# A change to a kernel

A Trainium2 kernel in raw Bass. Each change is traced through the code before it is run; then its result is given, and at the end why.

## The inputs

The reference program's inputs, by name, type and shape:

~~~text
x: float32 [2, 64, 1024]
ctx_4096: float32 [2, 1024, 1024]
L0_xattn_x1_scale: float32 [1]
L0_xattn_x1_zp: float32 [1]
L0_xattn_x2_scale: float32 [1]
L0_xattn_x2_zp: float32 [1]
L0_attn_in_proj_w: float32 [18560, 1024]
L0_attn_conv_w: float32 [10240, 1, 4]
L0_attn_conv_b: float32 [10240]
L0_attn_dt_bias: float32 [128]
L0_attn_A_log: float32 [128]
L0_attn_D: float32 [128]
L0_attn_norm_w: float32 [8192]
L0_attn_out_proj_w: float32 [1024, 8192]
L0_ffn_base_W: float32 [1024, 1024]
L0_ffn_router_W: float32 [8, 1024]
L0_ffn_lora_A: float32 [8, 1024, 16]
L0_ffn_lora_B: float32 [8, 16, 1024]
L1_xattn_W_lin1: float32 [128, 512]
L1_xattn_b_lin1: float32 [128]
L1_xattn_W_lin2: float32 [128, 512]
L1_xattn_b_lin2: float32 [128]
L1_xattn_W_conv1: float32 [64, 128]
L1_xattn_W_conv2: float32 [128, 128]
L1_xattn_W_conv3: float32 [64, 256]
L1_attn_weight: float32 [1024, 1024]
L1_attn_mask: int32 [1024, 1024]
L1_ffn_w12: float32 [2048, 1024]
L1_ffn_b12: float32 [2048]
L1_ffn_w3: float32 [1024, 1024]
L1_ffn_b3: float32 [1024]
~~~

## The kernel

This version passes the check below. Parts that the changes do not touch are left out, as marked.

~~~python
from contextlib import ExitStack
import concourse.bass as bass
from concourse import mybir
F32 = mybir.dt.float32
F16 = mybir.dt.float16
BF16 = mybir.dt.bfloat16
I32 = mybir.dt.int32
ALU = mybir.AluOpType
ACT = mybir.ActivationFunctionType
AX = mybir.AxisListType.X
P = 128
B, L, D = 2, 64, 1024
T = B * L
KC = D // P
HALF = 512
# ... lines 16 to 20 left out
NH, HD, NG, NS, CK = 128, 64, 8, 128, 4
# ... lines 22 to 27 left out
N = 1024
C = 64
NM = 4
WIN = 10
NHEAD = 4
CH = C // NHEAD
NT = N // P
BITS = 10
def fcopy(ap, dims, offset=0):
    return bass.AP(tensor=ap.tensor, offset=ap.offset + offset, ap=[list(ap.ap[0])] + [list(d) for d in dims])
class Kit:
# ... lines 39 to 42 left out
    def sem(self, name):
        return self.ctx.enter_context(self.nc.semaphore(name))
# ... lines 45 to 54 left out
def norm_vector(nc, v, k, n):
# ... lines 56 to 60 left out
    for i in range(2):
        cols = slice(i * HALF, (i + 1) * HALF)
        nc.vector.tensor_scalar(k.h[:, cols], k.x[:, cols], k.mv[:, 0:1], k.rstd[:, 0:1], ALU.subtract, ALU.mult).then_inc(n.stat, 1)
# ... lines 64 to 78 left out
def norm_copy_scalar(nc, act, k, n, banks=(0, 1)):
    act.wait_ge(n.turned, n.turns(1))
    nc.scalar.copy(k.hT[:, 0:4, :], k.ps[:, banks[0], :].rearrange("p (c t) -> p c t", t=P)).then_inc(n.copied, 1)
# ... lines 82 to 84 left out
def stage_quantised_product(nc, k, dr):
    CHUNKS, BUFS, KPC = 8, 8, 2
    with ExitStack() as ctx:
# ... lines 88 to 94 left out
        sc = k.sb("scales", [P, 4], F32, ctx)
# ... lines 96 to 101 left out
        s_x, s_sc, s_co = k.sem("q_x_in"), k.sem("q_scales_in"), k.sem("q_coords_in")
# ... lines 103 to 113 left out
        def _(sp):
            sp.dma_start(k.x[:, :], dr["x"]).then_inc(s_x, 16)
            for i, name in enumerate(("L0_xattn_x1_scale", "L0_xattn_x1_zp", "L0_xattn_x2_scale", "L0_xattn_x2_zp")):
                sp.dma_start(sc[:, i:i + 1], dr[name].partition_broadcast(P)).then_inc(s_sc, 16)
# ... lines 118 to 133 left out
        def _(pool):
            nc.gpsimd.memset(k.ident[:, :], 0.0).then_inc(s_const0, 1)
# ... lines 136 to 148 left out
        def _(v):
# ... lines 150 to 153 left out
            v.wait_ge(s_sc, 64)
            nc.vector.reciprocal(rec[:, 0:1], sc[:, 0:1]).then_inc(s_prm, 1)
            nc.vector.reciprocal(rec[:, 1:2], sc[:, 2:3]).then_inc(s_prm, 1)
            for i in range(2):
                nc.vector.tensor_scalar(off[:, i:i + 1], sc[:, 2 * i + 1:2 * i + 2], -1.0, QMID, ALU.mult, ALU.add).then_inc(s_prm, 1)
            nc.vector.tensor_tensor(s12[:, :], sc[:, 0:1], sc[:, 2:3], ALU.mult).then_inc(s_prm, 1)
            v.wait_ge(n.stat, n.stats(6))
            v.wait_ge(s_prm, 5)
            nc.vector.tensor_scalar(q1f, k.h[:, :], rec[:, 0:1], sc[:, 1:2], ALU.mult, ALU.add).then_inc(s_q1, 1)
# ... lines 163 to 165 left out
            nc.vector.tensor_scalar(q1[:, :], q1f, ROUND, ROUND + QMID, ALU.add, ALU.subtract).then_inc(s_q1, 1)
# ... lines 167 to 177 left out
            nc.vector.tensor_copy(k.coord[:, :], k.ps[:, 7, 0:B * 3 * NT]).then_inc(k.coord_ready, 1)
            for c in range(CHUNKS):
# ... lines 180 to 184 left out
                nc.vector.tensor_scalar(q2[:, b, kc:kc + KPC, :], buf, ROUND, ROUND + QMID, ALU.add, ALU.subtract).then_inc(s_q2, 1)
            v.wait_ge(s_mm, 1)
            v.wait_ge(s_q1, 9)
            for h in range(2):
                cols = slice(h * HALF, (h + 1) * HALF)
# ... lines 190 to 192 left out
            for h in range(2):
                cols = slice(h * HALF, (h + 1) * HALF)
# ... lines 195 to 201 left out
        def _(act):
# ... lines 203 to 206 left out
            for c in range(CHUNKS):
                if c == 2:
# ... lines 209 to 211 left out
                    for b in range(B):
                        nc.scalar.copy(q1z[:, b, :, b * L:(b + 1) * L], turned[:, :, b * L:(b + 1) * L]).then_inc(s_q1z, 1)
                buf = cbuf[c % BUFS]
                act.wait_ge(s_ctx[c % BUFS], 16 * (c // BUFS + 1))
                nc.scalar.activation(buf, buf, ACT.Identity, bias=sc[:, 3:4], scale=rec[:, 1:2]).then_inc(s_aff, 1)
        @block.tensor
        def _(pe):
            pe.wait_ge(s_const, 3)
            pe.wait_ge(s_co, 32)
            nc.tensor.transpose(k.ps[:, 7, 0:B * 3 * NT], crow[:, :], k.ident[0:B * 3 * NT, 0:B * 3 * NT]).then_inc(s_ct, 1)
# ... lines 222 to 242 left out
class SortKeys:
# ... lines 244 to 249 left out
    def link(self, ins):
        self.done += 1
        ins.then_inc(self.s_key, 1)
# ... lines 253 to 273 left out
        for var, order in enumerate(((0, 1, 2), (1, 0, 2))):
# ... lines 275 to 277 left out
    def transform(self, bits):
        vec, link = self.nc.vector, self.link
        X = [self.flat(1, i) for i in range(3)]
# ... lines 281 to 292 left out
    def finish(self):
        vec, w, link = self.nc.vector, self.w, self.link
        X = [self.flat(1, i) for i in range(3)]
# ... lines 296 to 317 left out
        vec.transpose(w.rows[:, :], self.k.keys[:, :]).then_inc(self.s_key, 1)
# ... lines 319 to 321 left out
def stage_mixer(nc, k, dr):
    TP = L + CK - 1
    NPAR = CK + 3
    G0 = 5
    with ExitStack() as ctx:
# ... lines 327 to 355 left out
        w.rows = sb("w_rows", [P, NM * B * NT])
        sem = lambda name: k.sem(f"m_{name}")
# ... lines 358 to 373 left out
        ps = k.ps
# ... lines 375 to 378 left out
        def _(sp):
# ... lines 380 to 382 left out
            def load_xg(g, q, first):
# ... lines 384 to 388 left out
                src = dr["w_in"][bass.ds(blk, 4)] if not first else dr["w_in"][blk:blk + 4]
                sp.dma_start(chunk(q), src.rearrange("j p c -> p j c")).then_inc(k.ring_in[q], 16)
            def load_out(g, h, first):
# ... lines 392 to 397 left out
                src = dr["w_out"][blk:blk + 4] if first else dr["w_out"][bass.ds(blk, 4)]
                sp.dma_start(chunk(4 + h), src.rearrange("j p c -> p j c")).then_inc(k.ring_in[4 + h], 16)
# ... lines 400 to 419 left out
            sp.dma_start(k.ring[:, 0:KC, :], dr["base_w"]).then_inc(k.moe_in, 16)
            sp.dma_start(k.ring[:, 8:10, :].rearrange("p a c -> p (a c)")[:, 0:KC * (ER + NE)], dr["lora_a_router"]).then_inc(k.moe_in, 16)
            sp.dma_start(k.ring[:, 10, :], dr["lora_b"]).then_inc(k.moe_in, 16)
        @block.tensor
        def _(pe):
            norm_tensor(nc, pe, k, n)
            pe.wait_ge(n.copied, n.copies)
            def project(weights, q, blocks):
                bank = q % 2
# ... lines 429 to 442 left out
            nc.tensor.transpose(ps[:, 2, P:2 * P], dta[:, :], k.ident[:, :]).then_inc(s_dtt, 1)
# ... lines 444 to 467 left out
            def group(g, first, final=False):
# ... lines 469 to 501 left out
                for h in range(GH):
                    for b in range(B):
                        rows = slice(b * L, (b + 1) * L)
# ... lines 505 to 518 left out
        def _(act):
# ... lines 520 to 528 left out
            def pad(bank, half):
                for b in range(B):
                    ins = nc.scalar.copy(xpad[:, 4 * half:4 * half + 4, b, CK - 1:TP],
                                         ps[:, bank, :].rearrange("p (j t) -> p j t", t=T)[:, :, b * L:(b + 1) * L])
                ins.then_inc(s_evac, 1)
# ... lines 534 to 554 left out
            def group(g, first, final=False):
# ... lines 556 to 574 left out
                for h in range(2):
# ... lines 576 to 578 left out
                    for j in range(4 * h, 4 * h + 4):
                        ins = nc.scalar.mul((xc if final else yn)[:, j, :], y[:, j, :], parg[:, j, CK + 2:CK + 3])
                    ins.then_inc(s_yn, 1)
# ... lines 582 to 589 left out
        def _(v):
# ... lines 591 to 619 left out
            def convolve(half, params, c):
                for i in range(CK):
# ... lines 622 to 624 left out
                    for j in range(4):
                        src, dst = xpad[:, 4 * half + j, :, tap:tap + L], xc[:, 4 * half + j, :].rearrange("p (b l) -> p b l", b=B)
                        if i == 0:
                            ins = vec.tensor_scalar(dst, src, params(j, tap), params(j, CK), ALU.mult, ALU.add)
                        else:
                            ins = vec.scalar_tensor_tensor(out=dst, in0=src, scalar=params(j, tap), in1=dst, op0=ALU.mult, op1=ALU.add)
                        ins.then_inc(s_cv, 1)
# ... lines 632 to 643 left out
            def rank(g):
                vec.tensor_copy(kcol[:, :], k.keys[:, bass.ds(g * NT, NT)]).then_inc(s_rk, 1)
# ... lines 646 to 659 left out
                vec.tensor_reduce(k.rank[:, bass.ds(g * NT, NT)], racc[:, :, :], AX, ALU.add).then_inc(s_rk, 1)
# ... lines 661 to 666 left out
            def after_out(g, bank=6):
# ... lines 668 to 671 left out
                for c in range(2):
                    cols = slice(c * HALF, (c + 1) * HALF)
                    vec.scalar_tensor_tensor(out=k.x[:, cols], in0=ps[:, bank + c, :], scalar=grs[:, 0:1], in1=k.x[:, cols],
                                             op0=ALU.mult, op1=ALU.add).then_inc(s_xup, 1)
            def group(g, first, final=False):
                if not first:
                    v.wait_ge(s_yn, 2 * g)
                vec.tensor_copy(parg[:, :, :].rearrange("p j c -> p (j c)"), par[:, bass.ds(g, 1), :].rearrange("p a c -> p (a c)")).then_inc(s_pg, 1)
# ... lines 680 to 693 left out
                vec.tensor_tensor(MT[:, :, :], decay[:, :, :], fcopy(gm[:, bass.ds(g, 1), :], [[0, GH], [1, L]]), ALU.mult).then_inc(s_M, 1)
# ... lines 695 to 698 left out
                for h in range(2):
                    v.wait_ge(s_xT, 2 * g + h + 1)
                    vec.tensor_tensor(xs[:, h * HALF:(h + 1) * HALF].rearrange("p (a d) -> p a d", d=HD),
                                      ps[:, 2 + h, :].rearrange("p (a d) -> p a d", d=HD),
                                      fcopy(dt_tok[:, bass.ds(g * GH + 8 * h, 8)], [[1, 8], [0, HD]]), ALU.mult).then_inc(s_xs, 1)
# ... lines 704 to 729 left out
        def _(pool):
            gp = nc.gpsimd
            gp.memset(tri_le[:, :], 1.0).then_inc(s_const0, 1)
            gp.memset(tri_gt[:, :], 0.0).then_inc(s_const0, 1)
            gp.memset(tri_s[:, :], 1.0).then_inc(s_const0, 1)
            gp.memset(ones[:, :], 1.0).then_inc(s_const, 1)
            gp.memset(xpad[:, :, :, :], 0.0).then_inc(s_const, 1)
# ... lines 737 to 740 left out
            for b in range(B):
                rows, cols = slice(b * L, (b + 1) * L), slice(b * L, (b + 1) * L)
# ... lines 743 to 745 left out
                gp.memset(tri_gt[rows, cols], 1.0).then_inc(s_const, 1)
# ... lines 747 to 750 left out
            def scaled_steps(g, first):
# ... lines 752 to 755 left out
                gp.tensor_tensor(seg_rhs[:, :, :], fcopy(adt_tok[:, bass.ds(g * GH, GH)], [[1, GH], [0, L]]),
                                 fcopy(tri_le[:, :], [[0, GH], [1, L]]), ALU.mult).then_inc(s_rhs, 1)
            def load_keys(g, first):
# ... lines 759 to 762 left out
                pool.dma_start(krow[:, :], bass.AP(tensor=row.tensor, offset=row.offset, ap=[[0, P], [1, N]])).then_inc(s_krow, 16)
                pool.dma_start(mchunk[:, :], dr["mask_t"][bass.ds(g * P, P), :]).then_inc(s_mch, 16)
            def gated(g, first):
                for h in range(2):
# ... lines 767 to 770 left out
                    gp.tensor_tensor(half(y), half(z), half(sgate), ALU.mult).then_inc(s_y, 1)
                pool.wait_ge(s_ysq, g + 1)
                for i, n in enumerate((4, 2, 1)):
# ... lines 774 to 776 left out
                    gp.tensor_tensor(flat(0), flat(0), flat(n), ALU.add).then_inc(s_sq, 1)
            pool.wait_ge(s_ext, 2)
            gp.partition_all_reduce(w.allmax[:, :], w.ext[:, :], P, bass.bass_isa.ReduceOp.max).then_inc(s_allmax, 1)
# ... lines 780 to 785 left out
            for q in range(4):
                pool.dma_start(bass.AP(tensor=keyd.tensor, offset=keyd.offset + q * row, ap=[[P, row], [row * P, 2], [1, row]]),
                               w.rows[q * row:(q + 1) * row, :].rearrange("c (a p) -> c a p", a=2)).then_inc(s_kd, 16)
# ... lines 789 to 799 left out
def stage_lora_experts(nc, k, dr):
    SCALING = 2.0
    with ExitStack() as ctx:
        sb = lambda name, shape, dt=F32: k.sb(name, shape, dt, ctx)
        prob, nmax, esum, ersum = sb("prob", [P, NE]), sb("nmax", [P, 1]), sb("esum", [P, 1]), sb("ersum", [P, 1])
        gt, eq, before = sb("gt", [P, NE, NE]), sb("eq", [P, NE, NE]), sb("before", [P, NE, NE])
        place, wsel = sb("place", [P, NE]), sb("wsel", [P, NE])
        mid, midT = sb("mid", [P, ER]), sb("midT", [P, T])
        sem = lambda name: k.sem(f"e_{name}")
# ... lines 809 to 811 left out
        ps = k.ps
# ... lines 813 to 818 left out
        def _(pe):
# ... lines 820 to 831 left out
            nc.tensor.transpose(ps[:, 5, 0:P], mid[:, :], k.ident[:, :]).then_inc(s_mt, 1)
            pe.wait_ge(s_mc, 1)
            for c in range(2):
                nc.tensor.matmul(ps[:, 3 + c, :], midT[:, :], k.ring[:, 10, c * HALF:(c + 1) * HALF], start=False, stop=True).then_inc(s_out, 1)
            hold_clock(nc, k, 7, 2 * HOLD)
        @block.scalar
        def _(act):
# ... lines 839 to 843 left out
            nc.scalar.copy(midT[:, :], ps[:, 5, 0:P]).then_inc(s_mc, 1)
            load_root(nc, k)
        @block.vector
        def _(v):
# ... lines 848 to 851 left out
            def link(ins):
                done[0] += 1
                ins.then_inc(s_r, 1)
# ... lines 855 to 877 left out
            vec.tensor_tensor(mid[:, :].rearrange("p (e r) -> p e r", e=NE), ps[:, 2, 0:ER].rearrange("p (e r) -> p e r", e=NE),
                              fcopy(wsel[:, :], [[1, NE], [0, RANK]]), ALU.mult).then_inc(s_r, 1)
            one_hots(range(4, PERMS))
            for c in range(2):
                cols = slice(c * HALF, (c + 1) * HALF)
                v.wait_ge(s_out, c + 1)
                vec.tensor_tensor(k.x[:, cols], ps[:, 3 + c, :], k.x[:, cols], ALU.add).then_inc(s_x, 1)
# ... lines 885 to 892 left out
def stage_sparse_linear_and_ffn(nc, k, dr, out):
    MB = D // P
    with ExitStack() as ctx:
# ... lines 896 to 900 left out
        sem = lambda name: k.sem(f"f_{name}")
# ... lines 902 to 905 left out
        ps = k.ps
        block = ctx.enter_context(nc.Block())
        @block.sync
        def _(sp):
# ... lines 910 to 916 left out
            for c in range(2):
                sp.wait_ge(s_fin, c + 1)
                sp.dma_start(out.rearrange("b l d -> (b l) d")[:, c * HALF:(c + 1) * HALF], k.x[:, c * HALF:(c + 1) * HALF]).then_inc(s_store, 16)
# ... lines 920 to 969 left out
        def _(v):
            norm_vector(nc, v, k, n5)
            norm_copy_vector(nc, v, k, n5)
            for c in range(2):
                cols = slice(c * HALF, (c + 1) * HALF)
                v.wait_ge(s_sp, c + 1)
                nc.vector.tensor_tensor(k.x[:, cols], ps[:, 2 + c, :], k.x[:, cols], ALU.add).then_inc(s_x, 1)
# ... lines 977 to 986 left out
            for c in range(2):
                cols = slice(c * HALF, (c + 1) * HALF)
                v.wait_ge(s_out, c + 1)
                nc.vector.tensor_tensor(k.x[:, cols], ps[:, 6 + c, :], k.x[:, cols], ALU.add).then_inc(s_fin, 1)
STEP, TRIO = 24, 3
STEPS = -(-N // STEP)
LEAD = WIN // 2
ROWS = TRIO * WIN
COLS = STEP * WIN
LASTN = N - LEAD - (STEPS - 1) * STEP + LEAD
REG = LASTN - LEAD
# ... lines 998 to 1000 left out
PERMS = 10
PRODUCTS = NM * B * NT
PHASES = 4
FIRST = 2 * PHASES
LAST = 3
TURN_LAG, PV_LAG, LINEAR_LAG, REDUCE_LAG = 2, 4, 5, 6
SCALE = 256.0
# ... lines 1008 to 1014 stand in the diff
def perm_buffer(layer, j):
    return (j if layer == 1 else PRODUCTS - 1 - j) % PERMS
class CloudConstants:
    def __init__(self, k):
        self.iota = k.sb("iota", [P, N], F16)
        self.X = [k.sb(f"X{u}", [P, 4, STEP // TRIO * 32], F16) for u in range(2)]
# ... lines 1021 to 1023 left out
        self.f16 = k.sb("f16", [P, N + STEP], F16)
        self.WC = [k.sb("WC1", [P, 3, P], BF16), k.sb("WC2", [P, 2, P], BF16)]
        self.lin_n, self.lin_c = k.sb("lin_n", [P, 2, 2, P], F32), k.sb("lin_c", [P, 2, NM, P], F32)
        self.conv, self.blin = k.sb("conv_t", [P, 2, P], F32), k.sb("b_lin", [P, 2, 1], F32)
        self.filled, self.shaped = k.sem("c_filled"), k.sem("c_shaped")
def cloud_constants(nc, pool, k, c):
    gp = nc.gpsimd
    for whole in (c.X[0], c.X[1], c.PP[0], c.PP[1], c.conv_d, c.blocks, c.f16, c.WC[0], c.WC[1]):
        gp.memset(whole[(slice(None),) * len(whole.shape)], 0.0).then_inc(c.filled, 1)
    gp.memset(c.rows_u[:, :], 1.0).then_inc(c.filled, 1)
    gp.memset(c.cols_v[:, :, :], -FAR).then_inc(c.filled, 1)
    gp.iota(c.iota[:, :], [[1, N]], base=0, channel_multiplier=0, allow_small_or_imprecise_dtypes=True).then_inc(c.filled, 1)
    pool.wait_ge(c.filled, 12)
    for q in range(4):
        gp.memset(c.blocks[32 * q:32 * q + 32, 32 * q:32 * q + 32], 1.0).then_inc(c.filled, 1)
    pool.wait_ge(c.filled, 16)
    made = 0
    for r in range(2):
        half = slice(r * C, (r + 1) * C)
        for m, cnt, value in ((c.rows_u[half, :].rearrange("p (s i) -> p s i", i=32), 4, 1.0), (c.cols_v[half, :, :], SLOTS, FAR)):
            gp.affine_select(out=m, in_=m, compare_op=ALU.is_ge, fill=0.0, base=0, pattern=[[0, cnt], [1, m.shape[2]]],
                             channel_multiplier=-WIN).then_inc(c.shaped, 1)
            pool.wait_ge(c.shaped, made + 1)
            gp.affine_select(out=m, in_=m, compare_op=ALU.is_ge, fill=0.0, base=WIN - 1, pattern=[[0, cnt], [-1, m.shape[2]]],
                             channel_multiplier=WIN).then_inc(c.shaped, 1)
            pool.wait_ge(c.shaped, made + 2)
            gp.affine_select(out=m, in_=m, compare_op=ALU.is_ge, fill=value, base=30, pattern=[[0, cnt], [0, m.shape[2]]],
                             channel_multiplier=-1).then_inc(c.shaped, 1)
            pool.wait_ge(c.shaped, made + 3)
            gp.affine_select(out=m, in_=m, compare_op=ALU.is_ge, fill=0.0, base=31, pattern=[[0, cnt], [0, m.shape[2]]],
# ... lines 1054 to 1056 left out
class Cloud:
    def __init__(self, k, ctx):
        sb = lambda name, shape, dt=F32: k.sb(name, shape, dt, ctx)
        made = k.cloud
        self.iota, self.X, self.PP, self.rows_u, self.cols_v = made.iota, made.X, made.PP, made.rows_u, made.cols_v
        self.conv_d, self.blocks, self.f16, self.WC = made.conv_d, made.blocks, made.f16, made.WC
        slots = lambda first, count: k.ring[:, first:first + count, :].rearrange("p a n -> p (a n)")
        self.perm = k.perm
# ... lines 1065 to 1070 stand in the diff
        self.fTr = k.ring[:, 0:4, :]
        self.S = [sb(f"S{u}", [P, 2 * SLOTS, ROWS]) for u in range(2)]
        self.mx = [sb(f"mx{u}", [P, 2 * SLOTS]) for u in range(2)]
        self.den = [sb(f"den{u}", [P, 2 * SLOTS]) for u in range(2)]
        self.PT = [sb(f"PT{u}", [P, 4, 2 * SLOTS, 32, 2], F16) for u in range(2)]
        self.PC = [sb(f"P_turned{u}", [P, 2 * SLOTS, 32, 2], F16) for u in range(2)]
        self.XR = [x.rearrange("p (s d) -> p s d", s=SLOTS) for x in (slots(7 + u // 2, 1).bitcast(F16)[:, u % 2 * N:(u % 2 + 1) * N] for u in range(PHASES))]
        self.OT = [sb(f"OT{u}", [P, 2, B, COLS]) for u in range(2)]
        self.step_sems = [k.sem(f"c_{i}") for i in ("X", "scores", "max", "shifted", "exp", "den", "P", "P_high", "P_low", "P_turned",
# ... lines 1080 to 1087 stand in the diff
        self.conv_2, self.flag = sb("conv3_last", [P, C]), sb("block_flags", [P, KC * 32])
        self.conv3_in = k.sem("conv3_in")
        self.WN = sb("WN", [P, 2, B, P])
        self.wparts, self.wrest = sb("WC_parts", [P, 3, P], BF16), sb("WC_rest", [P, P])
def stage_cloud_layer(nc, k, dr, c, layer):
    O = C * layer
    nb = 1 if layer == 1 else B
    with ExitStack() as ctx:
        sem = lambda name: k.sem(f"c{layer}_{name}")
# ... lines 1097 to 1109 stand in the diff
        def placed(it, ph):
            before = (layer - 1) * (STEPS - STEPS // 2 if ph % 2 == 0 else STEPS // 2)
            return it * 32 + 64 * before + (64 if ph % 2 == 0 else 32)
        s_end, s_std = sem("end"), sem("std")
        if layer == 1:
# ... lines 1115 to 1119 left out
        turns = n.turns if n else lambda count: count
        WC = c.WC[layer - 1]
        src = k.h if layer == 1 else c.f1
        ps = k.ps
        xt = [ps[:, bank, :].bitcast(F16) for bank in XT_BANK]
        block = ctx.enter_context(nc.Block())
        def walk(eng, body):
            for it in range(FIRST):
                body(it, lambda lag, it=it: (it - lag, (it - lag) % PHASES))
            with eng.Fori(FIRST // PHASES, (STEPS - LAST) // PHASES) as four:
# ... lines 1130 to 1135 left out
        after = lambda it, lag: not isinstance(it, int) or it >= lag
        @block.sync
        def _(sp):
            if layer == 1:
                for u in range(2):
                    sp.dma_start(c.PT[u][:, :, :, :, :].rearrange("p q s i w -> p q (s i w)"), fcopy(c.X[u][:, 0, :], [[0, 4], [1, N]])).then_inc(s_zero, 16)
            if layer == 1:
                sp.dma_start(c.conv_2[:, :], dr["conv3_last"]).then_inc(c.conv3_in, 16)
                for b in range(B):
                    rows = slice(b * C, (b + 1) * C)
                    sp.dma_start(c.conv_d[rows, :, rows], dr["conv3_diag"]).then_inc(c.conv3_in, 16)
            if layer == 1:
# ... lines 1148 to 1162 stand in the diff
                u = ph % 2
                sp.wait_ge(s_turned, t0 + it + 1)
                if draining(it):
                    sp.wait_ge(s_PV, t0 + it - 1)
                for q in range(4):
                    quad = slice(32 * q, 32 * q + 32)
# ... lines 1169 to 1171 left out
        def _(pe):
            hold_clock(nc, k, 5, HOLD)
            def weight_products():
# ... lines 1175 to 1178 left out
                for m in range(NM):
                    nc.tensor.matmul(ps[:, 6, 2 * O:3 * O], lin_c[:, m, :], conv[:, 0:O], start=m == 0, stop=m == NM - 1)
                nc.tensor.matmul(ps[:, 6, 3 * P:3 * P + 1], conv[:, :], blin[:, :], start=True, stop=True).then_inc(s_wp, 1)
# ... lines 1182 to 1184 left out
            if layer == 1:
                norm_tensor(nc, pe, k, n)
            else:
                for i in halves:
                    for j in range(4):
# ... lines 1190 to 1220 stand in the diff
            else:
                pe.wait_ge(s_both, 16 * 2 * B)
            def scores(it, ph):
                if not inside(it):
                    return
                pe.wait_ge(s_X, t0 + it + 1)
                if after(it, 1):
                    pe.wait_ge(s_sub, t0 + it)
                X = c.X[ph % 2]
                for r in range(2):
                    half = slice(r * C, (r + 1) * C)
                    nc.tensor.matmul(ps[:, S_BANK + r, 0:COLS], c.rows_u[half, :], c.cols_v[half, :, :].rearrange("p s i -> p (s i)"),
                                     start=True, stop=False)
                for slot in range(SLOTS):
                    ab, G = slot // 2, slot % 2
                    for q in range(4):
                        at = (G * 4 + q) * 32
                        for r in range(2):
                            half = slice(r * C, (r + 1) * C)
                            mm = nc.tensor.matmul(ps[32 * q:32 * q + 32, S_BANK + r, slot * ROWS:(slot + 1) * ROWS], X[half, ab, at:at + 32],
                                                  X[half, ab, at:at + ROWS], start=False, stop=slot == SLOTS - 1)
                mm.then_inc(s_S, 1)
            def rows(it, ph):
                if not inside(it):
# ... lines 1245 to 1252 stand in the diff
                mm.then_inc(s_xt, 1)
            def weighted_rows(it, ph):
                if not inside(it):
                    return
                pe.wait_ge(s_PT[ph % 2], placed(it, ph))
# ... lines 1258 to 1261 left out
                for slot in range(SLOTS):
                    at = slot % 4 * 4 * ROWS
                    for part in range(2):
                        for r in range(2):
                            half = slice(r * C, (r + 1) * C)
                            mm = nc.tensor.matmul(ps[half, O_BANK + slot // 4, at:at + 4 * ROWS], XR[:, slot, half], PT[:, :, r * SLOTS + slot, 0:ROWS, part],
                                                  start=part == 0, stop=part == 1)
                mm.then_inc(s_PV, 1)
            def linear(it, ph):
# ... lines 1271 to 1276 left out
                if layer == 1:
                    centre = fcopy(c.f16[:, bass.ds(it * STEP + LEAD, STEP)], [[1, STEP], [0, WIN]])
                else:
                    centre = fcopy(c.both[:, 0, bass.ds(it * STEP + LEAD, STEP)], [[N + STEP, B], [1, STEP], [0, WIN]])
# ... lines 1281 to 1290 left out
            def step(it, lagged):
                scores(*lagged(0))
                rows(*lagged(0))
# ... lines 1294 to 1298 left out
            if layer == 2:
                pe.wait_ge(c.conv3_in, 16 * (1 + B))
                pe.wait_ge(s_sub, t0 + STEPS)
                for half in range(2):
                    cols = slice(half * HALF, (half + 1) * HALF)
                    nc.tensor.matmul(ps[:, half, :], c.conv_d[:, 0, :], k.h[:, cols], start=True, stop=False)
                    mm = nc.tensor.matmul(ps[:, half, :], c.conv_d[:, 1, :], c.f1[:, cols], start=False, stop=False)
# ... lines 1306 to 1309 left out
        def _(act):
            sc = nc.scalar
            if layer == 1:
                norm_scalar(nc, act, k, n)
            for made, half in enumerate(halves):
                act.wait_ge(s_turn, turns(made + 1))
                sc.mul(c.spl[:, 0, 4 * half:4 * half + 4, :], ps[:, half, :].rearrange("p (c t) -> p c t", t=P), SCALE).then_inc(s_spl, 1)
            if n:
# ... lines 1318 to 1334 stand in the diff
                act.wait_ge(s_PV, t0 + it + 1)
                if after(it, 2):
                    act.wait_ge(s_H, t0 + it - 1)
                sc.copy(c.OT[ph % 2][:, :, :, :].rearrange("p a b n -> p a (b n)"), ps[:, O_BANK:O_BANK + 2, 0:2 * COLS]).then_inc(s_O, 1)
            def copy_rows(it, ph):
# ... lines 1340 to 1342 left out
                sc.copy(c.XR[ph][:, :, :].rearrange("p s d -> p (s d)"), xt[ph % 2]).then_inc(s_XR, 1)
            def high_part(it, ph):
# ... lines 1345 to 1349 left out
                sc.copy(c.PP[ph % 2][:, :, 0:ROWS, 0], c.S[ph % 2][:, :, :]).then_inc(s_hi, 1)
            def exponentials(it, ph):
# ... lines 1352 to 1355 left out
                sc.activation(S, S, ACT.Exp, scale=float((NM * CH) ** -0.5)).then_inc(s_E, 1)
# ... lines 1357 to 1362 left out
            for b in range(nb):
                act.wait_ge(s_end, nb)
                sc.activation(c.stdb[:, b:b + 1], c.mvb[:, b, 1:2], ACT.Sqrt, bias=k.eps[:, 0:1]).then_inc(s_std, 1)
        @block.vector
        def _(v):
# ... lines 1368 to 1370 left out
            def second_part(at, whole, first, made):
                v.wait_ge(s_spl, spl0 + made)
                vec.scalar_tensor_tensor(out=at, in0=whole, scalar=SCALE, in1=first, op0=ALU.mult, op1=ALU.subtract).then_inc(s_wc, 1)
            def weights():
                v.wait_ge(s_wp, wp0 + 1)
                for b in range(B):
                    at = b * C if layer == 1 else 0
                    vec.tensor_copy(c.WN[:, :, b, at:at + O], ps[:, 6, 0:2 * O].rearrange("p (a o) -> p a o", a=2)).then_inc(s_wc, 1)
                vec.tensor_copy(c.cb[:, :], ps[:, 6, 3 * P:3 * P + 1]).then_inc(s_wc, 1)
                rest = ps[:, 6, 2 * O:3 * O]
                for s in range(3):
                    if s:
                        v.wait_ge(s_wc, wc0 + 2 + B + 2 * s)
                        vec.tensor_tensor(c.wrest[:, 0:O], rest, c.wparts[:, s - 1, 0:O], ALU.subtract).then_inc(s_wc, 1)
                        rest = c.wrest[:, 0:O]
                        v.wait_ge(s_wc, wc0 + 3 + B + 2 * s)
                    vec.tensor_copy(c.wparts[:, s, 0:O], rest).then_inc(s_wc, 1)
                v.wait_ge(s_wc, wc0 + 2 + B + 1 + 5)
                for b in range(B):
                    rows = slice(b * C, (b + 1) * C)
                    if layer == 1:
                        vec.tensor_copy(WC[rows, :, b * C:(b + 1) * C], c.wparts[rows, :, 0:O]).then_inc(s_wc, 1)
                    else:
                        vec.tensor_copy(WC[rows, 0:2 - b, :], c.wparts[rows, b:3:2, 0:O]).then_inc(s_wc, 1)
            for made, half in enumerate(halves):
# ... lines 1396 to 1402 stand in the diff
                    weights()
                if layer == 1 and j == 4 * NT:
# ... lines 1405 to 1411 stand in the diff
                for i in range(LEAD):
                    vec.tensor_copy(c.pre[:, :, i, 0:i + LEAD + 1], c.fsT[:, :, 0:i + LEAD + 1]).then_inc(s_fs, 1)
                    if i < LEAD - 1:
                        vec.tensor_copy(c.pre[:, :, i, i + LEAD + 1:WIN], ends(i + LEAD, [[0, WIN - i - LEAD - 1]])).then_inc(s_fs, 1)
            def reduce(it, ph):
# ... lines 1417 to 1420 left out
                cols = LASTN * WIN if last else COLS
                raw = c.f1[:, None, :] if layer == 1 else c.f2[:, :, :]
                H = ps[:, H_BANK + ph % 2, 0:nb * COLS].rearrange("p (b n) -> p b n", b=nb)
                for b in range(nb):
                    st = c.stats[:, b, it, :] if isinstance(it, int) else c.stats[:, b, bass.ds(it, 1), :].rearrange("p a s -> p (a s)")
                    vec.bn_stats(st, H[:, b, 0:cols])
                win = H.rearrange("p b (n j) -> p b n j", j=WIN)
                if last:
                    vec.tensor_reduce(raw[:, :, N - REG:N], win[:, :, 0:REG, :], AX, ALU.max)
                    ins = vec.tensor_reduce(raw[:, :, 0:LEAD], win[:, :, REG:LASTN, :], AX, ALU.max)
                else:
                    ins = vec.tensor_reduce(raw[:, :, bass.ds(it * STEP + LEAD, STEP)], win, AX, ALU.max)
                ins.then_inc(s_red, 1)
            def shift(it, ph):
# ... lines 1435 to 1444 left out
                vec.tensor_tensor(S[:, :, :].rearrange("p (r s) i -> p r s i", r=2), scores,
                                  fcopy(c.mx[u][:, :], [[SLOTS, 2], [1, SLOTS], [0, ROWS]]), ALU.subtract).then_inc(s_sub, 1)
# ... lines 1447 to 1476 left out
            vec.tensor_scalar(c.shift[:, 0:nb], c.mvb[:, 0:nb, 0], c.cb[:, 0:1], c.cb[:, 0:1], ALU.add, ALU.subtract).then_inc(s_end, 1)
# ... lines 1478 to 1481 left out
            for b in range(nb):
                vec.tensor_scalar(raws[b], raws[b], c.shift[:, b:b + 1], c.rsb[:, b:b + 1], ALU.subtract, ALU.mult).then_inc(s_end, 1)
            for b in range(nb):
                v.wait_ge(s_end, nb + 3 + b)
                vec.scalar_tensor_tensor(out=raws[b], in0=raws[b], scalar=0.2, in1=raws[b], op0=ALU.mult, op1=ALU.max).then_inc(s_end, 1)
            v.wait_ge(s_end, 3 * nb + 2)
        @block.gpsimd
        def _(pool):
# ... lines 1490 to 1504 stand in the diff
                u = ph % 2
                if after(it, 2):
                    pool.wait_ge(s_xt, t0 + it - 1)
                start, point, trio = [[c.W, 4], [1, WIN]], [[N, 4], [0, WIN]], lambda dims, cnt, step: [dims[0], [TRIO * step, cnt], [step, TRIO], dims[1]]
# ... lines 1509 to 1515 stand in the diff
                ins = gp.tensor_tensor(fcopy(c.X[u][:, 0, 0:1], full(cnt)),
                                       fcopy(c.fsT[:, 0, bass.ds(it * STEP, 1)], trio(start, cnt, 1)),
                                       fcopy(c.fTr[:, 0, bass.ds(it * STEP + LEAD, 1)], trio(point, cnt, 1)), ALU.subtract)
                if last:
                    gp.memset(c.X[u][:, :, LASTN // TRIO * 32 + LASTN % TRIO * WIN:], 0.0)
                    for i in range(cnt * TRIO, LASTN):
                        at = i // TRIO * 32 + i % TRIO * WIN
                        n0 = it * STEP + LEAD + i if i < REG else i - REG
                        near = c.fsT[:, :, n0 - LEAD:n0 - LEAD + WIN] if i < REG else c.pre[:, :, n0, :]
                        ins = gp.tensor_tensor(c.X[u][:, :, at:at + WIN], near, fcopy(c.fTr[:, 0, n0:n0 + 1], [[N, 4], [0, WIN]]), ALU.subtract)
                ins.then_inc(s_X, 1)
            def normalise(it, ph):
# ... lines 1528 to 1531 left out
                gp.tensor_tensor(S, S, fcopy(c.den[ph % 2][:, :], [[1, 2 * SLOTS], [0, ROWS]]), ALU.mult).then_inc(s_P, 1)
            def low_part(it, ph):
                if not inside(it):
                    return
                PP = c.PP[ph % 2]
                pool.wait_ge(s_hi, t0 + it + 1)
                gp.tensor_tensor(PP[:, :, 0:ROWS, 1], c.S[ph % 2][:, :, :], PP[:, :, 0:ROWS, 0], ALU.subtract).then_inc(s_lo, 1)
            def step(it, lagged):
# ... lines 1540 to 1546 stand in the diff
                pool.wait_ge(k.wt_in, 16)
                w = k.wt[:, :, :].rearrange("p k (n j) -> p (k n) j", j=32)
                gp.tensor_tensor(w, w, fcopy(c.flag[:, :], [[1, KC * 32], [0, 32]]), ALU.mult)
def stage_cloud_output(nc, k, dr, c):
    with ExitStack() as ctx:
        sb = lambda name, shape, dt=F32: k.sb(name, shape, dt, ctx)
        res = c.fsg[:, 0:NT // 2, :].rearrange("p t d -> p (t d)")
        stats, mv, std, rs = sb("o_stats", [P, 2, 6]), sb("o_mv", [P, 2]), sb("o_std", [P, 1]), sb("o_rs", [P, 1])
        sem = lambda name: k.sem(f"o_{name}")
        s_h, s_st, s_std, s_x = (sem(i) for i in ("h", "stat", "std", "x"))
        ps = k.ps
        block = ctx.enter_context(nc.Block())
        @block.tensor
        def _(pe):
            for half in range(2):
                cols = slice(half * HALF, (half + 1) * HALF)
                for b in range(B):
                    mm = nc.tensor.matmul(ps[b * C:(b + 1) * C, half, :], c.conv_2[:, :], c.f2[:, b, cols], start=False, stop=True)
# ... lines 1565 to 1567 left out
        def _(act):
            act.wait_ge(s_st, 3)
            nc.scalar.activation(std[:, :], mv[:, 1:2], ACT.Sqrt, bias=k.eps[:, 0:1]).then_inc(s_std, 1)
        @block.vector
        def _(v):
            vec = nc.vector
            for half in range(2):
                v.wait_ge(s_h, half + 1)
                vec.bn_stats(stats[:, half, :], ps[:, half, :]).then_inc(s_st, 1)
            v.wait_ge(s_st, 2)
            vec.bn_aggr(mv[:, :], stats[:, :, :]).then_inc(s_st, 1)
            v.wait_ge(s_std, 1)
            vec.reciprocal(rs[:, :], std[:, :]).then_inc(s_st, 1)
            v.wait_ge(s_st, 4)
            for half in range(2):
                cols = slice(half * HALF, (half + 1) * HALF)
                vec.tensor_scalar(res[:, cols], ps[:, half, :], mv[:, 0:1], rs[:, 0:1], ALU.subtract, ALU.mult).then_inc(s_st, 1)
            v.wait_ge(s_st, 6)
            vec.scalar_tensor_tensor(out=res[:, :], in0=res[:, :], scalar=0.2, in1=res[:, :], op0=ALU.mult, op1=ALU.max).then_inc(s_st, 1)
            v.wait_ge(s_st, 7)
            for half in range(2):
                cols = slice(half * HALF, (half + 1) * HALF)
                vec.tensor_tensor(k.x[:, cols], res[:, cols], k.x[:, cols], ALU.add).then_inc(s_x, 1)
# ... lines 1591 to 1599 left out
def host_layout(inp, np):
# ... lines 1601 to 1624 left out
    for layer, perm in ((1, (2, 0, 3, 1)), (2, (1, 3, 0, 2))):
# ... lines 1626 to 1632 left out
    d["conv3_diag"] = w[:2 * C].reshape(2, C, C).transpose(1, 0, 2)
    d["conv3_last"] = w[2 * C:]
    return {n: np.ascontiguousarray(v) for n, v in d.items()}
def build(nc, dr, out):
    with ExitStack() as ctx:
# ... lines 1638 to 1641 left out
        k.ident = k.sb("ident", [P, P], F32)
# ... lines 1643 to 1650 left out
        k.coord = k.sb("coord", [P, B * 3 * NT], F32)
        k.keys = k.sb("keys", [P, NM * B * NT], F32)
        k.rank = k.sb("rank", [P, NM * B * NT], F32)
        k.msum = k.sb("msum", [P, KC * 32], F32)
        k.ring_in = [k.sem(f"ring_in{i}") for i in range(6)]
        k.norm_stat, k.norm_std, k.norm_turned, k.norm_copied = (k.sem(f"norm_{i}") for i in ("stat", "std", "turned", "copied"))
        k.moe_in = k.sem("moe_in")
# ... lines 1658 to 1663 stand in the diff
        stage_quantised_product(nc, k, dr)
        stage_mixer(nc, k, dr)
        stage_lora_experts(nc, k, dr)
        stage_point_cloud(nc, k, dr)
        stage_sparse_linear_and_ffn(nc, k, dr, out)
def kernel(**inputs):
# ... lines 1670 to 1674 left out
    dr = {n: nc.dram_tensor(f"in_{n}", a.shape, mybir.dt.from_np(a.dtype), kind="ExternalInput").ap() for n, a in arrays.items()}
    out = nc.dram_tensor("out_0", (B, L, D), F32, kind="ExternalOutput").ap()
# ... lines 1677 to 1679 left out
~~~

## The check

Each version is built for the chip and then run in the instruction-level simulator with its race detector on. The run must end, and the outputs must be finite and agree with the reference within bounds. A version can fail by a data race, a semaphore race, a deadlock, NaN or inf, wrong values, a read of memory that it has not written, or a refusal by the build. The simulator fills memory that was never written with NaN and refuses most reads of bytes that still belong to an earlier tile.

## Change 1, to the kernel above

~~~diff
--- before.py
+++ after.py
@@ -1008,7 +1008,7 @@
 PARTS_AND_WEIGHTS = 2 + B + 1 + 5 + B
 def sort_order(layer, j):
     j = j if layer == 1 else PRODUCTS - 1 - j
-    return j // (NM * NT), j // NT % NM, j % NT
+    return j % B, j // (B * NT), j // B % NT
 def rank_column(layer, j):
     b, m, t = sort_order(layer, j)
     return (m * B + b) * NT + t
@@ -1065,6 +1065,7 @@
         self.spl = slots(9, 1).bitcast(F16).rearrange("p (s t c) -> p s t c", s=2, t=NT)
         self.both = sb("f16_both", [P, B, N + STEP], F16)
         self.fsg = slots(7, 2).rearrange("p (t d) -> p t d", t=NT)
+        self.sorted = [k.ring[:, 7 + u, :] for u in range(2)]
         self.W = N + WIN - 1 - LEAD
         self.fsT = sb("sortedT", [P, 4, self.W])
         self.pre = sb("first_windows", [P, 4, LEAD, WIN])
@@ -1080,8 +1081,10 @@
                                                     "X_turned", "X_rows", "PV", "O", "H", "reduced")]
         self.placed = [k.sem(f"c_P_placed{u}") for u in range(2)]
         self.order_sems = [k.sem(f"c_{i}") for i in ("split", "f16", "weight_products", "parts_and_weights", "centre_copied", "perm",
-                                                     "ordered", "rows", "sorted_turned", "sorted_copied", "windows")]
+                                                     "ordered", "sorted_rows", "placed_head", "placed_tail", "windows")]
+        self.placed_sorted = [k.sem(f"c_placed_sorted{i}") for i in range(NM - 1)]
         self.stats = sb("stats", [P, B, STEPS, 6])
+        self.rows_kept, self.kept = k.rows_kept, k.sem("c_rows_kept")
         self.mvb, self.stdb, self.rsb, self.shift, self.cb = sb("mvb", [P, B, 2]), sb("stdb", [P, B]), sb("rsb", [P, B]), sb("shift", [P, B]), sb("cb", [P, 1])
         self.f1, self.f2 = k.ring[:, 4, :], k.ring[:, 5:7, :]
         self.lin_n, self.lin_c, self.conv, self.blin = made.lin_n, made.lin_c, made.conv, made.blin
@@ -1097,13 +1100,16 @@
         if layer == 1:
             s_zero = sem("placed_zeros")
         s_turn = k.norm_turned if layer == 1 else sem("turned")
-        s_spl, s_f16, s_wp, s_wc, s_cc, s_perm, s_ord, s_row, s_st, s_sc, s_fs = c.order_sems
-        spl0, f160, wp0, wc0, cc0, perm0, ord0, row0, st0, sc0, fs0 = ((layer - 1) * i for i in (
-            2, 2, 1, PARTS_AND_WEIGHTS, 16 * B * NHEAD * NM, PRODUCTS - PERMS, PRODUCTS, B * NM, 8, 8, 2 * LEAD))
-        order = [sort_order(layer, j)[:2] for j in range(0, PRODUCTS, NT)]
+        s_spl, s_f16, s_wp, s_wc, s_cc, s_perm, s_ord, s_row, s_head, s_tail, s_fs = c.order_sems
+        spl0, f160, wp0, wc0, cc0, perm0, ord0, row0, head0, tail0, fs0 = ((layer - 1) * i for i in (
+            2, 2, 1, PARTS_AND_WEIGHTS, 16 * 2 * NM, PRODUCTS - PERMS, NM * NT, 2 * NM, 16 * 8, 16 * 8, 2 * LEAD))
+        methods = [sort_order(layer, j)[1] for j in range(0, PRODUCTS, B * NT)]
         halves = (0, 1) if layer == 1 else (1, 0)
-        batches = (order[0][0], order[-1][0])
-        turned_order = [(half, a) for half in range(2) for a in range(2)]
+        heads = [(b, a, r) for b in range(B) for a in range(2) for r in range(2)]
+        s_sc = c.placed_sorted
+        def place_sorted(eng, i, b, a, r, cols):
+            at, to = b * C + (a * 2 + r) * CH, r * C + methods[i] * CH
+            return eng.dma_start(c.fsT[to:to + CH, a * B + b, cols], c.sorted[i % 2][at:at + CH, cols])
         (s_X, s_S, s_max, s_sub, s_E, s_den, s_P, s_hi, s_lo, s_turned, s_xt, s_XR, s_PV, s_O, s_H, s_red) = c.step_sems
         t0 = STEPS * (layer - 1)
         s_PT = c.placed
@@ -1148,15 +1154,30 @@
                 sp.wait_ge(n.stat, n.stats(6))
             for a in range(2):
                 for b in range(B):
-                    for r in range(2):
-                        for m in range(NM):
-                            at, to = b * C + (a * 2 + r) * CH, r * C + m * CH
-                            sp.dma_start(c.fTr[to:to + CH, a * B + b, :], src[at:at + CH, :]).then_inc(s_cc, 16)
+                    at, to = b * C + a * 2 * CH, (a * B + b) * 2 * CH
+                    sp.dma_start(c.rows_kept[to:to + 2 * CH, :], src[at:at + 2 * CH, :]).then_inc(c.kept, 16)
+            sp.wait_ge(c.kept, 64 * layer)
+            for r in range(2):
+                for m in range(NM):
+                    to = r * C + m * CH
+                    sp.dma_start(c.fTr[to:to + CH, :, :],
+                                 bass.AP(tensor=c.rows_kept.tensor, offset=c.rows_kept.offset + r * CH * N,
+                                         ap=[[N, CH], [2 * CH * N, 2 * B], [1, N]])).then_inc(s_cc, 16)
             if layer == 2:
                 sp.wait_ge(s_f16, f160 + 2)
                 for to in range(2):
                     for b in range(B):
                         sp.dma_start(c.both[to * C:(to + 1) * C, b, :], c.f16[b * C:(b + 1) * C, :]).then_inc(s_both, 16)
+            for i in range(NM - 1):
+                sp.wait_ge(s_row, row0 + 2 * (i + 1))
+                for b, a, r in heads:
+                    place_sorted(sp, i, b, a, r, slice(0, N)).then_inc(s_sc[i], 16)
+            sp.wait_ge(s_row, row0 + 2 * NM - 1)
+            for b, a, r in heads[:4]:
+                place_sorted(sp, NM - 1, b, a, r, slice(0, HALF)).then_inc(s_head, 16)
+            sp.wait_ge(s_row, row0 + 2 * NM)
+            for b, a, r in heads:
+                place_sorted(sp, NM - 1, b, a, r, slice(HALF, N)).then_inc(s_tail, 16)
             def place(it, ph):
                 if not inside(it):
                     return
@@ -1190,31 +1211,28 @@
                         mm = nc.tensor.transpose(ps[:, i, j * P:(j + 1) * P], src[:, (4 * i + j) * P:(4 * i + j + 1) * P], k.ident[:, :])
                     mm.then_inc(s_turn, 1)
             hold_clock(nc, k, 5, 2 * HOLD)
-            for i, (b, m) in enumerate(order):
+            for i in range(NM):
+                bank = 2 * ((i + 1) % 2)
                 if i >= 2:
-                    pe.wait_ge(s_row, row0 + i - 1)
+                    pe.wait_ge(s_row, row0 + 2 * (i - 1))
                 for at in range(NT):
-                    j = i * NT + at
+                    j = (i * NT + at) * B
                     t = sort_order(layer, j)[2]
                     if i == 0 and at in (0, NT // 2):
                         pe.wait_ge(s_wc, wc0 + (1 if at == 0 else 2))
+                    if i == 1 and at == 0:
+                        pe.wait_ge(s_wc, wc0 + 2)
                     if j >= PERMS:
-                        pe.wait_ge(s_perm, perm0 + j - PERMS + 1)
-                    for pt in range(NT):
+                        pe.wait_ge(s_perm, perm0 + j - PERMS + B)
+                    for half in range(2):
                         for s in range(2):
-                            mm = nc.tensor.matmul(ps[:, (i + halves[0]) % 2, pt * C:(pt + 1) * C], c.perm[:, perm_buffer(layer, j), pt * P:(pt + 1) * P],
-                                                  c.spl[:, s, t, b * C:(b + 1) * C], start=at + pt + s == 0,
-                                                  stop=at == NT - 1 and pt == NT - 1 and s == 1)
+                            for x in range(B):
+                                b = sort_order(layer, j + x)[0]
+                                mm = nc.tensor.matmul(ps[b * C:(b + 1) * C, bank + half, :], c.spl[:, s, t, b * C:(b + 1) * C],
+                                                      c.perm[:, perm_buffer(layer, j + x), half * HALF:(half + 1) * HALF],
+                                                      start=at + s == 0, stop=at == NT - 1 and s == 1)
                     mm.then_inc(s_ord, 1)
-                if i % NM == NM - 1:
-                    pe.wait_ge(s_row, row0 + i + 1)
-                    for n_turned, (half, a) in enumerate(turned_order):
-                        g = i // NM * 4 + n_turned
-                        if g >= 2:
-                            pe.wait_ge(s_sc, sc0 + g - 1)
-                        for j in range(4):
-                            mm = nc.tensor.transpose(ps[:, 2 + g % 2, j * P:(j + 1) * P], c.fsg[:, 4 * half + j, a * P:(a + 1) * P], k.ident[:, :])
-                        mm.then_inc(s_st, 1)
+            pe.wait_ge(s_row, row0 + 2 * NM)
             pe.wait_ge(s_wc, wc0 + PARTS_AND_WEIGHTS)
             if layer == 1:
                 pe.wait_ge(s_f16, f160 + 2)
@@ -1245,8 +1263,6 @@
                     return
                 if after(it, 2):
                     pe.wait_ge(s_XR, t0 + it - 1)
-                elif it == 0:
-                    pe.wait_ge(s_sc, sc0 + 8)
                 for slot in range(SLOTS):
                     ab, G = slot // 2, slot % 2
                     mm = nc.tensor.transpose(xt[ph % 2][:, slot * P:(slot + 1) * P], c.X[ph % 2][:, ab, G * P:(G + 1) * P], k.identh[:, :])
@@ -1318,17 +1334,17 @@
                 act.wait_ge(n.stat, n.stats(6))
             sc.copy(c.f16[:, 0:N], src[:, :]).then_inc(s_f16, 1)
             sc.copy(c.f16[:, N:N + LEAD], src[:, 0:LEAD]).then_inc(s_f16, 1)
-            for i, (b, m) in enumerate(order):
+            for i in range(NM):
+                bank = 2 * ((i + 1) % 2)
                 act.wait_ge(s_ord, ord0 + NT * (i + 1))
-                if i == NM:
-                    act.wait_ge(s_st, st0 + 4)
-                sc.mul(fcopy(c.fsg[:, :, m * CH:], [[2 * P, NT], [C, NHEAD], [1, CH]]),
-                       ps[:, (i + halves[0]) % 2, :].rearrange("p (t h c) -> p t h c", t=NT, h=NHEAD), 1 / SCALE).then_inc(s_row, 1)
-                if i % NM == NM - 1:
-                    for n_turned, (half, a) in enumerate(turned_order):
-                        g = i // NM * 4 + n_turned
-                        act.wait_ge(s_st, st0 + g + 1)
-                        sc.copy(c.fsT[:, a * B + b, half * HALF:(half + 1) * HALF], ps[:, 2 + g % 2, :]).then_inc(s_sc, 1)
+                if i >= 2:
+                    act.wait_ge(s_sc[i - 2], head0 + 16 * 8)
+                for half in range(2):
+                    sc.mul(c.sorted[i % 2][:, half * HALF:(half + 1) * HALF], ps[:, bank + half, :], 1 / SCALE).then_inc(s_row, 1)
+                    if i == NM - 1 and half == 0:
+                        act.wait_ge(s_row, row0 + 2 * NM - 1)
+                        for b, a, r in heads[4:]:
+                            place_sorted(act, i, b, a, r, slice(0, HALF)).then_inc(s_head, 16)
             def unload(it, ph):
                 if not inside(it):
                     return
@@ -1396,7 +1412,7 @@
                 second_part(c.spl[:, 1, 4 * half:4 * half + 4, :], ps[:, half, :].rearrange("p (c t) -> p c t", t=P),
                             c.spl[:, 0, 4 * half:4 * half + 4, :], made + 1)
             for j in range(PERMS, PRODUCTS):
-                v.wait_ge(s_ord, ord0 + j - PERMS + 1)
+                v.wait_ge(s_ord, ord0 + (j - PERMS) // B + 1)
                 at = rank_column(layer, j)
                 vec.tensor_scalar(c.perm[:, perm_buffer(layer, j), :], c.iota[:, :], k.rank[:, at:at + 1], None, ALU.is_equal).then_inc(s_perm, 1)
                 if j == 3 * NT:
@@ -1405,7 +1421,10 @@
                     v.wait_ge(s_sum, 1)
                     vec.tensor_scalar(c.flag[:, :], ps[:, 7, 0:KC * 32], 0.0, None, ALU.is_gt)
             def edges():
-                v.wait_ge(s_sc, sc0 + 8)
+                for i in range(NM - 1):
+                    v.wait_ge(s_sc[i], head0 + 16 * 8)
+                v.wait_ge(s_head, head0 + 16 * 8)
+                v.wait_ge(s_tail, tail0 + 16 * 8)
                 row = c.W
                 ends = lambda at, dims: fcopy(c.fsT[:, 0, at:], [[row, 4]] + dims)
                 vec.tensor_copy(c.fsT[:, :, N:row], ends(N - 1, [[0, row - N]])).then_inc(s_fs, 1)
@@ -1490,15 +1509,10 @@
             gp = nc.gpsimd
             if layer == 1:
                 pool.wait_ge(s_zero, 32)
-            pool.wait_ge(s_cc, cc0 + 16 * B * NHEAD * NM)
-            def first_differences():
-                for landed, a, count, b in ((4, 0, 2, batches[0]), (5, 0, 1, batches[1]), (6, 1, 1, batches[1])):
-                    pool.wait_ge(s_sc, sc0 + landed)
-                    ab = a * B + b
-                    ins = gp.tensor_tensor(fcopy(c.X[0][:, ab, :], [[B * STEP // TRIO * 32, count], [32, STEP // TRIO], [WIN, TRIO], [1, WIN]]),
-                                           fcopy(c.fsT[:, ab, :], [[B * c.W, count], [TRIO, STEP // TRIO], [1, TRIO], [1, WIN]]),
-                                           fcopy(c.fTr[:, ab, LEAD:], [[B * N, count], [TRIO, STEP // TRIO], [1, TRIO], [0, WIN]]), ALU.subtract)
-                ins.then_inc(s_X, 1)
+            pool.wait_ge(s_cc, cc0 + 16 * 2 * NM)
+            for i in range(NM - 1):
+                pool.wait_ge(s_sc[i], head0 + 16 * 8)
+            pool.wait_ge(s_head, head0 + 16 * 8)
             def differences(it, ph):
                 if not inside(it):
                     return
@@ -1509,7 +1523,7 @@
                 full = lambda cnt: [[STEP // TRIO * 32, 4], [32, cnt], [WIN, TRIO], [1, WIN]]
                 last = isinstance(it, int) and it == STEPS - 1
                 if isinstance(it, int) and it == 2:
-                    pool.wait_ge(s_sc, sc0 + 8)
+                    pool.wait_ge(s_tail, tail0 + 16 * 8)
                 if last:
                     pool.wait_ge(s_fs, fs0 + 2 * LEAD)
                 cnt = REG // TRIO if last else STEP // TRIO
@@ -1540,7 +1554,7 @@
                 normalise(*lagged(0))
                 differences(*lagged(-2))
                 low_part(*lagged(0))
-            first_differences()
+            differences(0, 0)
             differences(1, 1)
             walk(pool, step)
             if layer == 2:
@@ -1658,6 +1672,7 @@
         k.coord_ready = k.sem("coord_ready")
         k.ps = ctx.enter_context(nc.psum_tensor("ps", [P, 8, HALF], F32))
         k.lin_in, k.wt_in, k.w3_in = k.sem("lin_in"), k.sem("wt_in"), k.sem("w3_in")
+        k.rows_kept = nc.dram_tensor("cloud_rows", [P, N], F32).ap()
         k.cloud = CloudConstants(k)
         k.ring, k.wt = k.sb("ring", [P, 16, D], F32), k.sb("wt", [P, KC, D], F32)
         k.perm = k.ring[:, 16 - PERMS // 2:16, :].rearrange("p a n -> p (a n)").bitcast(F16).rearrange("p (u n) -> p u n", n=N)
~~~

### Trace

**Step 1, the hunks.**
- `sort_order`: batch becomes fastest, then tile `t`, then method `m`.
- `Cloud`: `self.sorted` views ring slots 7 and 8. Two of the order semaphores become `placed_head`/`placed_tail`. `placed_sorted` (3), `kept` and `rows_kept` are added.
- `stage_cloud_layer`: new offsets, `methods`, `heads`, `place_sorted`.
- Sync: `fTr` is filled through DRAM `cloud_rows`. Sorted rows go to `fsT` by DMA.
- Tensor: products write transposed rows into banks 2/3 and 0/1. The transposes and their `s_sc` waits go.
- Scalar: evacuates to `c.sorted` and issues four DMAs.
- Vector: perm wait and `edges` waits change.
- GpSimd: `first_differences` is replaced by `differences(0, 0)`. `build` adds the DRAM tensor.

**Step 2, names and unpacking.** The order list has 11 names: split, f16, weight_products, parts_and_weights, centre_copied, perm, ordered, sorted_rows, placed_head, placed_tail, windows. The target unpacks 11, and the offsets tuple has 11. All printed uses of `order`, `batches`, `turned_order`, `s_st` and the old scalar `s_sc` are removed. `k.rows_kept` is set in `build` before any stage runs. Semaphores grow by four. The full total has left-out parts; the Trainium skill gives 256 per core, and the printed names come nowhere near it.

**Step 3, the order of products.** PRODUCTS = 64. Layer 1, i=0, at=0: j=0,1 gives (b0,m0,t0), (b1,m0,t0). Middle, i=2, at=3: j=38,39 gives m=2, t=19%8=3, b=0,1. Last: j=62,63, m=3, t=7. Layer 2 reverses: j=0,1 become 63,62, so b=1,0, m=3, t=7. `methods` is 0..3 in layer 1 and 3..0 in layer 2, as indexed by i. Does the split half arrive in time? Layer 2 starts at t=7, in half 1, which `halves = (1, 0)` makes first; the wait for `wc0 + 2` at at=4 covers the other half. The ten layer 2 starting buffers are (63-j)%10, which hold layer 1's products 54..63, the same (b,m,t).

**Step 4, the perm ring.** The PE needs perms j and j+1, built as number j+1-10+1 = j-8, and waits `j - PERMS + B` = j-8. The vector engine overwrites the buffer of j-10 after `(j - PERMS) // B + 1` pair counts: j=10 and 11 need 1, j=63 needs 27. The PE posts 32 per layer and `ord0` moves by `NM * NT` = 32. At j=10 the PE needs perms 10 and 11, which need only pair 0. No cycle.

**Step 5, the matmul.** Stationary `c.spl[:, s, t, b*C:(b+1)*C]` is 128 points by 64 channels. Moving is the one-hot, 128 by 512, both F16. Output partitions are 64b to 64b+63 and 512 fp32 columns: one bank, starting at 0 or 64, a legal column tile. The result is channels by sorted position, the former product transposed. Could one `start` clear another group's bits? Starts occur at at=0, s=0 once per half and b; these are distinct banks or distinct pairs of quadrants, and the PSUM page confines the clear to bank × quadrants written. Two groups never share one.

**Step 6, banks.** i=0 uses 2,3; i=1 uses 0,1; i=2 uses 2,3; i=3 uses 0,1. At i=2 the wait is `row0 + 2`, both evacuations of i=0; at i=3 it is 4, both of i=1. Banks 0,1 held the turned source, read by scalar and vector. i=1 follows `wc0 + 2`, both `second_part` reads, each of which waited on `s_spl`, so the scalar reads precede it too. After the loop the PE waits `row0 + 2 * NM`, so the removed `s_sc` wait in `rows` has its bank protection replaced.

**Step 7, the DRAM trip.** `at = b*C + a*2*CH`, `to = (a*B+b)*32`: four writes of 32 rows fill all 128 rows. `kept` reaches 64 per layer, and sync waits `64 * layer` before reading, a full completion count. The read with offset r*16*1024 and steps [1024,16],[32768,4],[1,1024] yields row (a*B+b)*32 + r*16 + c into `fTr[to+c, a*B+b]`. That matches the old copy. Eight DMAs give 128 on `s_cc`, as the pool waits. Layer 2 rewrites these rows after layer 1's pool had waited for the reads.

**Step 8, placing rows.** Source `b*C + (a*2+r)*CH` goes to `r*C + methods[i]*CH`, slot a*B+b. The old code put head h=2a+r at column h*C+m*CH and transposed by a: the same place. Each DMA's SBUF sides take 16 partitions through dim 0. Each `s_sc[i]` gets 8×16=128 per layer; `s_head` gets 4 from sync and 4 from scalar, 128; `s_tail` 128. `head0` and `tail0` are 128 in layer 2. All waits ask for the full sum, so partial engine counts cannot satisfy them.

**Step 9, reuse of slots 7 and 8.** Can i=2 overwrite `sorted[0]` while it is being read? Scalar waits `s_sc[i - 2]` first; i=3 does so for `sorted[1]`. The four scalar DMAs read their own queue's output: `act.wait_ge(s_row, row0 + 2 * NM - 1)` is 7, reached by half 0 of i=3. Sync waits 7, then 8.

`XR[0]`, `XR[1]` lie in slot 7, `XR[2]`, `XR[3]` in slot 8. `XR[0]` follows X 0, hence the pool's waits on `s_sc[0..2]` and head. Tail reads slot 8, columns 512 up, which is `XR[3]`. That is written for step 3, after X 3, and `differences(2)` has waited `s_tail` before it. The overlap looked the most dangerous, and the order is transitive.

**Step 10, differences.** `differences(0, 0)` reads `fsT` columns 0..32, and step 1 up to 56, all inside the 512 of head. Step 41 reads to 984+32=1016, under 1024; step 42 waits `s_fs`. `after(0, 2)` is false, so no stale wait. It posts one `s_X`, as the removed function did. Its access patterns are those already used for step 1: four free dims. `edges` waits all five groups before reading column N-1 or writing N onward.

**Step 11, cycles among queues.** Scalar i=2 needs `s_sc[0]` from sync; sync needs `s_row` 2, posted before, and in layer 2 `s_f16`, posted ahead of scalar's loop. PE i=3 needs `s_row` 4. Vector's `weights()` needs `s_wp`; its call on the PE is in left-out lines before the changed loop. No ring closes.

**Step 12, weighing.** No fault is found. The riskiest access is the tail DMA's read of slot 8 beside `XR[3]`; `pool.wait_ge(s_tail, tail0 + 16 * 8)` at step 2 closes it. Residual doubt lies in left-out lines such as `one_hots` and bank constants. The forecast is a pass.

Verdict before the run: it passes the check (chance of passing: 88 in 100).

### Result

The version passed the check. It also gave the right result on a Trainium2 chip.

## Why change 1 passed

A near version failed with a semaphore race:

~~~text
SemaphoreRace: Activation (I-5252) waits for semaphore $215 c_placed_sorted >= 128, which can be met by SP (I-2835) (incremented it to 16), SP (I-2836) (incremented it to 32), SP (I-2837) (incremented it to 48), SP (I-2838) (incremented it to 64), SP (I-2839) (incremented it to 80), SP (I-2840) (incremented it to 96), SP (I-2841) (incremented it to 112), SP (I-2842) (incremented it to 128) and also by SP (I-2844) (incremented it to 144), SP (I-2845) (incremented it to 160), SP (I-2846) (incremented it to 176), SP (I-2847) (incremented it to 192), SP (I-2848) (incremented it to 208), SP (I-2849) (incremented it to 224), SP (I-2850) (incremented it to 240), SP (I-2851) (incremented it to 256): [cut]
~~~

From that version to this one (the hunks that bear on the fault; 2 others are left out):

~~~diff
--- before.py
+++ after.py
@@ -1082,5 +1082,6 @@
         self.placed = [k.sem(f"c_P_placed{u}") for u in range(2)]
         self.order_sems = [k.sem(f"c_{i}") for i in ("split", "f16", "weight_products", "parts_and_weights", "centre_copied", "perm",
-                                                     "ordered", "sorted_rows", "placed_sorted", "placed_head", "placed_tail", "windows")]
+                                                     "ordered", "sorted_rows", "placed_head", "placed_tail", "windows")]
+        self.placed_sorted = [k.sem(f"c_placed_sorted{i}") for i in range(NM - 1)]
         self.stats = sb("stats", [P, B, STEPS, 6])
         self.rows_kept, self.kept = k.rows_kept, k.sem("c_rows_kept")
@@ -1100,10 +1101,11 @@
             s_zero = sem("placed_zeros")
         s_turn = k.norm_turned if layer == 1 else sem("turned")
-        s_spl, s_f16, s_wp, s_wc, s_cc, s_perm, s_ord, s_row, s_sc, s_head, s_tail, s_fs = c.order_sems
-        spl0, f160, wp0, wc0, cc0, perm0, ord0, row0, sc0, head0, tail0, fs0 = ((layer - 1) * i for i in (
-            2, 2, 1, PARTS_AND_WEIGHTS, 16 * 2 * NM, PRODUCTS - PERMS, NM * NT, 2 * NM, 16 * 8 * (NM - 1), 16 * 8, 16 * 8, 2 * LEAD))
+        s_spl, s_f16, s_wp, s_wc, s_cc, s_perm, s_ord, s_row, s_head, s_tail, s_fs = c.order_sems
+        spl0, f160, wp0, wc0, cc0, perm0, ord0, row0, head0, tail0, fs0 = ((layer - 1) * i for i in (
+            2, 2, 1, PARTS_AND_WEIGHTS, 16 * 2 * NM, PRODUCTS - PERMS, NM * NT, 2 * NM, 16 * 8, 16 * 8, 2 * LEAD))
         methods = [sort_order(layer, j)[1] for j in range(0, PRODUCTS, B * NT)]
         halves = (0, 1) if layer == 1 else (1, 0)
         heads = [(b, a, r) for b in range(B) for a in range(2) for r in range(2)]
+        s_sc = c.placed_sorted
         def place_sorted(eng, i, b, a, r, cols):
             at, to = b * C + (a * 2 + r) * CH, r * C + methods[i] * CH
@@ -1170,5 +1172,5 @@
                 sp.wait_ge(s_row, row0 + 2 * (i + 1))
                 for b, a, r in heads:
-                    place_sorted(sp, i, b, a, r, slice(0, N)).then_inc(s_sc, 16)
+                    place_sorted(sp, i, b, a, r, slice(0, N)).then_inc(s_sc[i], 16)
             sp.wait_ge(s_row, row0 + 2 * NM - 1)
             for b, a, r in heads[:4]:
@@ -1337,5 +1339,5 @@
                 act.wait_ge(s_ord, ord0 + NT * (i + 1))
                 if i >= 2:
-                    act.wait_ge(s_sc, sc0 + 16 * 8 * (i - 1))
+                    act.wait_ge(s_sc[i - 2], head0 + 16 * 8)
                 for half in range(2):
                     sc.mul(c.sorted[i % 2][:, half * HALF:(half + 1) * HALF], ps[:, bank + half, :], 1 / SCALE).then_inc(s_row, 1)
~~~

The riskiest place is the reuse of `c.sorted[0]`. At `i == 2` the scalar engine overwrites it, while the eight DMAs of `i == 0` may still be reading it and the eight of `i == 1` are already in flight. Sync issues the second group after only `sp.wait_ge(s_row, row0 + 2 * (i + 1))`, which does not wait for the first group to land.

In the near version both groups ended in `.then_inc(s_sc, 16)`, and scalar waited for `sc0 + 16 * 8 * (i - 1)`, which is 128 in layer 1. The message names this wait: `c_placed_sorted >= 128` can be met by SP I-2835 to I-2842 and also by I-2844 to I-2851. By their order and counts, the first eight are the DMAs of `i == 0`, the other eight those of `i == 1`.

The deciding rule is in the DMA page: completions of two DMAs in flight on one semaphore can fill each other's count.

The passing version posts `s_sc[i]` and waits `act.wait_ge(s_sc[i - 2], head0 + 16 * 8)`. In layer 1 only eight DMAs post each semaphore, so 128 needs all eight. Layer 2 waits for 256, all sixteen of that semaphore. `s_head` takes DMAs from two queues, but every wait on it asks for the whole sum.

The given chip result was right; no chip run of the near version is given.

The trace in hindsight. The forecast was right. Steps 8 and 9 decided it: eight DMAs per semaphore, waits that "ask for the full sum", and scalar waiting on `s_sc[i - 2]` before reusing the slot. Step 2's "nowhere near it" for semaphores was a guess: the near version's message prints id $215, and the full list is left out. Step 6 closes `rows` with the bank constants left out, and step 11 rests on the unprinted call of `weight_products()` on the tensor engine; the vector engine's `weights()` call is printed. The pass settles these for build and simulator.

To carry over. Where groups of DMAs in flight guard alternating buffers, check that each wait short of the final sum counts a semaphore which a later group raises only after that wait, or only after the increments that the wait counts.
